# Semaphores for the interaction-row loads of the final batch block, which is handled as two half-block runs

A Trainium2 kernel in raw Bass, reviewed for correctness before it was run.

## The reference

~~~python
import numpy as np
import jax
import jax.numpy as jnp
def _softmax(x, axis=-1):
    return jax.nn.softmax(x, axis=axis)
def _gelu(x):
    return jax.nn.gelu(x, approximate=True)
def _silu(x):
    return jax.nn.silu(x)
def _sigmoid(x):
    return jax.nn.sigmoid(x)
def _layernorm(x, axis=-1, eps=1e-05):
    m = jnp.mean(x, axis=axis, keepdims=True)
    v = jnp.var(x, axis=axis, keepdims=True)
    return (x - m) / jnp.sqrt(v + eps)
def _scatter_add(tgt, idx, src, axis=0):
    return tgt.at[idx].add(src)
def _segment_sum(src, seg, n):
    return jax.ops.segment_sum(src, seg, n)
kernel_name = 'mk_dlrm_tower_d1_rec_r8_ea8353'
def setup_inputs(seed: int=0):
    np.random.seed(seed)
    _w = jnp.asarray
    def _rec_inputs():
        import jax
        import jax.numpy as jnp
        _tk = jax.random.key(seed)
        ids = jnp.stack([jax.random.randint(jax.random.fold_in(_tk, 200 + f), (2048,), 0, v, jnp.int32) for f, v in enumerate([1000, 1250, 1250, 1250, 1250, 1000, 1250, 1000, 1250, 125000, 12500, 1000, 1250, 1000, 1000, 1000, 12500, 1250, 1000, 12500, 1250, 12500, 1250, 1000, 12500, 1000])], axis=1)
        tbl_0 = 0.05 * jax.random.normal(jax.random.fold_in(_tk, 500 + 0), (1000, 128), jnp.float32)
        tbl_1 = 0.05 * jax.random.normal(jax.random.fold_in(_tk, 500 + 1), (1250, 128), jnp.float32)
        tbl_2 = 0.05 * jax.random.normal(jax.random.fold_in(_tk, 500 + 2), (1250, 128), jnp.float32)
        tbl_3 = 0.05 * jax.random.normal(jax.random.fold_in(_tk, 500 + 3), (1250, 128), jnp.float32)
        tbl_4 = 0.05 * jax.random.normal(jax.random.fold_in(_tk, 500 + 4), (1250, 128), jnp.float32)
        tbl_5 = 0.05 * jax.random.normal(jax.random.fold_in(_tk, 500 + 5), (1000, 128), jnp.float32)
        tbl_6 = 0.05 * jax.random.normal(jax.random.fold_in(_tk, 500 + 6), (1250, 128), jnp.float32)
        tbl_7 = 0.05 * jax.random.normal(jax.random.fold_in(_tk, 500 + 7), (1000, 128), jnp.float32)
        tbl_8 = 0.05 * jax.random.normal(jax.random.fold_in(_tk, 500 + 8), (1250, 128), jnp.float32)
        tbl_9 = 0.05 * jax.random.normal(jax.random.fold_in(_tk, 500 + 9), (125000, 128), jnp.float32)
        tbl_10 = 0.05 * jax.random.normal(jax.random.fold_in(_tk, 500 + 10), (12500, 128), jnp.float32)
        tbl_11 = 0.05 * jax.random.normal(jax.random.fold_in(_tk, 500 + 11), (1000, 128), jnp.float32)
        tbl_12 = 0.05 * jax.random.normal(jax.random.fold_in(_tk, 500 + 12), (1250, 128), jnp.float32)
        tbl_13 = 0.05 * jax.random.normal(jax.random.fold_in(_tk, 500 + 13), (1000, 128), jnp.float32)
        tbl_14 = 0.05 * jax.random.normal(jax.random.fold_in(_tk, 500 + 14), (1000, 128), jnp.float32)
        tbl_15 = 0.05 * jax.random.normal(jax.random.fold_in(_tk, 500 + 15), (1000, 128), jnp.float32)
        tbl_16 = 0.05 * jax.random.normal(jax.random.fold_in(_tk, 500 + 16), (12500, 128), jnp.float32)
        tbl_17 = 0.05 * jax.random.normal(jax.random.fold_in(_tk, 500 + 17), (1250, 128), jnp.float32)
        tbl_18 = 0.05 * jax.random.normal(jax.random.fold_in(_tk, 500 + 18), (1000, 128), jnp.float32)
        tbl_19 = 0.05 * jax.random.normal(jax.random.fold_in(_tk, 500 + 19), (12500, 128), jnp.float32)
        tbl_20 = 0.05 * jax.random.normal(jax.random.fold_in(_tk, 500 + 20), (1250, 128), jnp.float32)
        tbl_21 = 0.05 * jax.random.normal(jax.random.fold_in(_tk, 500 + 21), (12500, 128), jnp.float32)
        tbl_22 = 0.05 * jax.random.normal(jax.random.fold_in(_tk, 500 + 22), (1250, 128), jnp.float32)
        tbl_23 = 0.05 * jax.random.normal(jax.random.fold_in(_tk, 500 + 23), (1000, 128), jnp.float32)
        tbl_24 = 0.05 * jax.random.normal(jax.random.fold_in(_tk, 500 + 24), (12500, 128), jnp.float32)
        tbl_25 = 0.05 * jax.random.normal(jax.random.fold_in(_tk, 500 + 25), (1000, 128), jnp.float32)
        _rk = jax.random.fold_in(_tk, 7)
        r_bottom_output = -0.000520686 + 1.00062 * jax.random.normal(jax.random.fold_in(_rk, 101), (2048, 128), jnp.float32)
        W_top1 = 0.0456912 * jax.random.normal(jax.random.fold_in(_tk, 801), (479, 512), jnp.float32)
        W_top2 = 0.0441942 * jax.random.normal(jax.random.fold_in(_tk, 802), (512, 256), jnp.float32)
        W_top3 = 0.0625 * jax.random.normal(jax.random.fold_in(_tk, 803), (256, 1), jnp.float32)
        b_top1 = jnp.zeros((512,), jnp.float32)
        b_top2 = jnp.zeros((256,), jnp.float32)
        return (r_bottom_output, ids, tbl_0, tbl_1, tbl_2, tbl_3, tbl_4, tbl_5, tbl_6, tbl_7, tbl_8, tbl_9, tbl_10, tbl_11, tbl_12, tbl_13, tbl_14, tbl_15, tbl_16, tbl_17, tbl_18, tbl_19, tbl_20, tbl_21, tbl_22, tbl_23, tbl_24, tbl_25, W_top1, b_top1, W_top2, b_top2, W_top3)
    r_bottom_output, ids, tbl_0, tbl_1, tbl_2, tbl_3, tbl_4, tbl_5, tbl_6, tbl_7, tbl_8, tbl_9, tbl_10, tbl_11, tbl_12, tbl_13, tbl_14, tbl_15, tbl_16, tbl_17, tbl_18, tbl_19, tbl_20, tbl_21, tbl_22, tbl_23, tbl_24, tbl_25, W_top1, b_top1, W_top2, b_top2, W_top3 = _rec_inputs()
    def _L0_rec_setup():
        import jax, jax.numpy as jnp
        import numpy as np
        NUM_FEATURES = 27
        _TRIU_I, _TRIU_J = np.triu_indices(NUM_FEATURES, k=1)
        key = jax.random.key(seed)
        k1, k2 = jax.random.split(key)
        bottom_output = jax.random.normal(k1, (2048, 128), dtype=jnp.float32)
        embeddings = jax.random.normal(k2, (2048, 26, 128), dtype=jnp.float32)
        return {'bottom_output': bottom_output, 'embeddings': embeddings}
    _L0_rec_all = _L0_rec_setup()
    _L0_rec_in = {k: v for k, v in _L0_rec_all.items() if k in ()}
    del _L0_rec_all
    return {'r_bottom_output': r_bottom_output, 'ids': ids, 'tbl_0': tbl_0, 'tbl_1': tbl_1, 'tbl_2': tbl_2, 'tbl_3': tbl_3, 'tbl_4': tbl_4, 'tbl_5': tbl_5, 'tbl_6': tbl_6, 'tbl_7': tbl_7, 'tbl_8': tbl_8, 'tbl_9': tbl_9, 'tbl_10': tbl_10, 'tbl_11': tbl_11, 'tbl_12': tbl_12, 'tbl_13': tbl_13, 'tbl_14': tbl_14, 'tbl_15': tbl_15, 'tbl_16': tbl_16, 'tbl_17': tbl_17, 'tbl_18': tbl_18, 'tbl_19': tbl_19, 'tbl_20': tbl_20, 'tbl_21': tbl_21, 'tbl_22': tbl_22, 'tbl_23': tbl_23, 'tbl_24': tbl_24, 'tbl_25': tbl_25, 'W_top1': W_top1, 'b_top1': b_top1, 'W_top2': W_top2, 'b_top2': b_top2, 'W_top3': W_top3}
def reference(r_bottom_output, ids, tbl_0, tbl_1, tbl_2, tbl_3, tbl_4, tbl_5, tbl_6, tbl_7, tbl_8, tbl_9, tbl_10, tbl_11, tbl_12, tbl_13, tbl_14, tbl_15, tbl_16, tbl_17, tbl_18, tbl_19, tbl_20, tbl_21, tbl_22, tbl_23, tbl_24, tbl_25, W_top1, b_top1, W_top2, b_top2, W_top3):
    import jax
    import jax.numpy as jnp
    def _L0_rec_ref(bottom_output, embeddings):
        import jax, jax.numpy as jnp
        import numpy as np
        NUM_FEATURES = 27
        _TRIU_I, _TRIU_J = np.triu_indices(NUM_FEATURES, k=1)
        all_emb = jnp.concatenate([bottom_output[:, None, :], embeddings], axis=1)
        gram = jnp.einsum('bfd,bgd->bfg', all_emb, all_emb)
        return gram[:, _TRIU_I, _TRIU_J]
    e = jnp.stack([tbl_0[ids[:, 0]], tbl_1[ids[:, 1]], tbl_2[ids[:, 2]], tbl_3[ids[:, 3]], tbl_4[ids[:, 4]], tbl_5[ids[:, 5]], tbl_6[ids[:, 6]], tbl_7[ids[:, 7]], tbl_8[ids[:, 8]], tbl_9[ids[:, 9]], tbl_10[ids[:, 10]], tbl_11[ids[:, 11]], tbl_12[ids[:, 12]], tbl_13[ids[:, 13]], tbl_14[ids[:, 14]], tbl_15[ids[:, 15]], tbl_16[ids[:, 16]], tbl_17[ids[:, 17]], tbl_18[ids[:, 18]], tbl_19[ids[:, 19]], tbl_20[ids[:, 20]], tbl_21[ids[:, 21]], tbl_22[ids[:, 22]], tbl_23[ids[:, 23]], tbl_24[ids[:, 24]], tbl_25[ids[:, 25]]], axis=1)
    z = _L0_rec_ref(r_bottom_output, e)
    z = z.reshape(z.shape[0], -1)
    h = jnp.concatenate([z, r_bottom_output], axis=1)
    h = jnp.maximum(h @ W_top1 + b_top1, 0.0)
    h = jnp.maximum(h @ W_top2 + b_top2, 0.0)
    y = h @ W_top3
    return y
_drawn_inputs = setup_inputs
def setup_inputs(seed=0):
    import zlib
    import numpy as np
    out = dict(_drawn_inputs(seed))
    spreads = {'b_top1': (0.0, 0.1), 'b_top2': (0.0, 0.1)}
    factors = {}
    for name, (base, spread) in spreads.items():
        noise = np.random.default_rng([zlib.crc32(name.encode()), seed]).standard_normal(out[name].shape)
        drawn = base * np.exp(spread * noise) if base else spread * noise
        out[name] = jnp.asarray(drawn.astype(out[name].dtype))
    for name, factor in factors.items():
        out[name] = (out[name] * factor).astype(out[name].dtype)
    return out
~~~

## The kernel before

This version failed with a semaphore race:

~~~text
SemaphoreRace: SP (I-235) increments semaphore 132:pairs_in0 from 448 to 464 and is not ordered after PE (I-1855)'s wait for it >= 448, which can be met by SP (I-219) (incremented it to 400), SP (I-220) (incremented it to 416), SP (I-221) (incremented it to 432), SP (I-222) (incremented it to 448) and also by SP (I-220) (incremented it to 416), SP (I-221) (incremented it to 432), SP (I-222) (incremented it to 448) and this update: on hardware the wait may pass after either.
~~~

~~~python
from contextlib import ExitStack
import numpy as np
import concourse.bass as bass
from concourse import mybir
F32 = mybir.dt.float32
F16 = mybir.dt.float16
F32R = mybir.dt.float32r
I32 = mybir.dt.int32
ALU = mybir.AluOpType
ACT = mybir.ActivationFunctionType
P = 128
BATCH = 2048
D = 128
NTAB = 26
NF = NTAB + 1
FP = 32
TILES = BATCH // P
TB = 2
BLOCKS = TILES // TB
NB = TB * P
S = 4
Q = P // S
QB = TB * Q
UQ = 16
UNITS = Q // UQ
K = (NF - 1) // 2
FC = 9
PC = FC * K
NC = NF // FC
GW = NF + K
H1, H2 = 512, 256
V = 1000
VP = 125
VC = V // VP
SPLIT = 2
PICKED = [0, 5, 7, 11, 13, 14, 15]
X = len(PICKED)
TABLE_AT = [f for f in range(NTAB) if f not in PICKED] + PICKED
R = NF - X
ORDER = [0] + [f + 1 for f in TABLE_AT]
def cut(start, sizes, end):
    out = []
    for n in sizes:
        out.append(range(start, start + n))
        start += n
    assert start == end
    return out
ROWS = cut(0, [4, 4, 4, 4, 3, 1], R)
PICKS = cut(R, [2, 2, 2, 1], NF)
NR, NP = len(ROWS), len(PICKS)
HOT = 2
assert NP % HOT == 0
STEPS = [("gram", 1, 0), ("rows", 0, 0), ("gram", 1, 1), ("pick", 0), ("rows", 0, 1), ("pick", 1),
         ("rows", 0, 2), ("pick", 2), ("rows", 0, 3), ("pick", 3), ("rows", 0, 4), ("rows", 0, 5),
         ("dense", 1), ("gram", 0, 0), ("rows", 1, 0), ("gram", 0, 1), ("rows", 1, 1),
         ("rows", 1, 2), ("dense", 2), ("rows", 1, 3), ("rows", 1, 4), ("rows", 1, 5), ("dense", 3)]
LAST_STEPS = STEPS[:STEPS.index(("dense", 1))] + [
    ("gram", 0, 0), ("rows", 1, 0), ("gram", 0, 1), ("dense", 1), ("bottom", 0), ("rows", 1, 1), ("rows", 1, 2),
    ("dense", 2), ("rows", 1, 3), ("dense", 3), ("rows", 1, 4), ("dense", 1, 0), ("rows", 1, 5)]
GROUP_AT = {step: n for n, step in enumerate(s for s in STEPS if s[0] in ("pick", "rows"))}
GROUPS = len(GROUP_AT)
RING = 4
assert GROUPS % RING == 0
assert list(GROUP_AT) == [s for s in LAST_STEPS if s[0] in ("pick", "rows")]
FEAT_START = [min(GROUP_AT["rows", t, 0], GROUP_AT["pick", 0]) for t in range(TB)]
FEAT_END = [max(GROUP_AT["rows", t, NR - 1], GROUP_AT["pick", NP - 1]) + 1 for t in range(TB)]
ROWS_END = [GROUP_AT["rows", t, NR - 1] + 1 for t in range(TB)]
MLP = 7
RUNS = BLOCKS + 1
SP_SAMPLES, POOL_SAMPLES = (0, 1), (2, 3)
def pair_rows():
    rows = []
    for f in range(NF):
        for k in range(1, K + 1):
            a, b = sorted((ORDER[f], ORDER[(f + k) % NF]))
            rows.append(a * NF - a * (a + 1) // 2 + b - a - 1)
    return rows
def wait(eng, sem, value):
    if isinstance(value, int) and value <= 0:
        return
    eng.wait_ge(sem, value)
def tower(nc, bottom, idx_rows, idx_cols, tables, w1p, w1b, b1, w2, b2, w3, consts, out):
    with ExitStack() as ctx:
        def sb(name, shape, dt=F32):
            return ctx.enter_context(nc.sbuf_tensor(name, shape, dt))
        def sem(name):
            return ctx.enter_context(nc.semaphore(name))
        const = sb("const", [P, P + VC])
        ident = const[:, 0:P]
        w1p_sb = sb("w1p_sb", [PC, NC, H1])
        w1b_sb = sb("w1b_sb", [P, H1])
        w2_sb = sb("w2_sb", [P, H1 // P, H2])
        w3_sb = sb("w3_sb", [P, H2 // P])
        b1_sb = sb("b1_sb", [P, H1 // P])
        b2_sb = sb("b2_sb", [P, H2 // P])
        parts = sb("parts", [VP, X, SPLIT, VC, D], F32R)
        raw = [sb(f"raw{n}", [VP, VC, D]) for n in range(2)]
        idx = [sb(f"idx{t}", [P, R - 1], I32) for t in range(TB)]
        rows = [sb(f"rows{t}", [P, R, D]) for t in range(TB)]
        feat = [sb(f"feat{t}", [P, Q, S, FP]) for t in range(TB)]
        ids32 = sb("ids32", [P, X * NB], I32)
        ids16 = sb("ids16", [P, X * NB], F16)
        onehot = [sb(f"onehot{h}", [VP, VC, 2 * NB], F32R) for h in range(HOT)]
        gram = sb("gram", [P, NF, QB])
        gram_last = gram[:, :, :].rearrange("p g q -> p (g q)").rearrange("p (t g q) -> p t g q", t=TB, g=NF)
        pairs = sb("pairs", [PC, NC, S, QB])
        pairs_last = [sb(f"pairs_last{t}", [PC, NC, S, Q]) for t in range(TB)]
        botT = sb("botT", [P, S, TB, Q])
        h1 = sb("h1", [P, H1 // P, NB])
        h2 = sb("h2", [P, H2 // P, NB])
        y = sb("y", [1, BLOCKS, NB])
        scratch = nc.dram_tensor("scratch", (BLOCKS - 1, P, GW, QB), F32, kind="Internal").ap()
        scratch_last = nc.dram_tensor("scratch_last", (TB, P, GW, Q), F32, kind="Internal").ap()
        turn_ps = ctx.enter_context(nc.psum_tensor("turn_ps", [P, RING, 4, P], F32))
        gram_ps = ctx.enter_context(nc.psum_tensor("gram_ps", [P, 2, 512], F32))
        mlp_ps = ctx.enter_context(nc.psum_tensor("mlp_ps", [P, 2, 2, NB], F32))
        const_in = sem("const_in")
        weights_in = sem("weights_in")
        raw_in = [sem(f"raw_in{n}") for n in range(2)]
        split = sem("split")
        part_lo = sem("part_lo")
        pad_zero = sem("pad_zero")
        idx_in = [sem(f"idx_in{t}") for t in range(TB)]
        bottom_in = [sem(f"bottom_in{t}") for t in range(TB)]
        ids_in = sem("ids_in")
        gathered = [[sem(f"gathered{t}_{k}") for k in range(NR)] for t in range(TB)]
        tile_open = sem("tile_open")
        group_done = sem("group_done")
        group_out = sem("group_out")
        ids_fp16 = sem("ids_fp16")
        onehot_done = sem("onehot_done")
        unit_done = sem("unit_done")
        unit_out = sem("unit_out")
        gram_stored = sem("gram_stored")
        pairs_in = [sem(f"pairs_in{c}") for c in range(NC)]
        last_pairs_in = [sem(f"last_pairs_in{c}") for c in range(NC)]
        last_pairs_pool = [sem(f"last_pairs_pool{c}") for c in range(NC)]
        bot_done = sem("bot_done")
        mlp_done = sem("mlp_done")
        mlp_out = sem("mlp_out")
        y_stored = sem("y_stored")
        block = ctx.enter_context(nc.Block())
        def pair_rows_of(scratch_of, c, s):
            flat = scratch_of[s * FP:(s + 1) * FP, :, :].rearrange("f g q -> (f g) q")
            at = FC * c * (GW + 1) + 1
            return flat[at:at + FC * (GW + 1), :].rearrange("(f g) n -> f g n", g=GW + 1)[:, 0:K, :]
        def load_last_pairs(eng, samples, loaded):
            eng.wait_ge(gram_stored, 2 * 16 * RUNS)
            for c in range(NC):
                for s in samples:
                    eng.dma_start(pairs_last[TB - 1][:, c, s, :], pair_rows_of(scratch_last[TB - 1], c, s))\
                        .then_inc(loaded[c], 16)
        @block.sync
        def _(sp):
            def load_ids(b):
                wait(sp, ids_fp16, b)
                sp.dma_start(ids32[:, :], idx_cols[b].to_broadcast((P, X * NB))).then_inc(ids_in, 16)
            def load_tile(b, t):
                T = TB * b + t
                wait(sp, group_done, GROUPS * (b - 1) + ROWS_END[t])
                sp.dma_start(idx[t][:, :], idx_rows[T]).then_inc(idx_in[t], 16)
                sp.dma_start(rows[t][:, 0, :], bottom[T]).then_inc(bottom_in[t], 16)
            def store_gram(units, gram_of, scratch_of):
                sp.wait_ge(unit_out, units)
                sp.dma_start(scratch_of[:, 0:NF, :], gram_of).then_inc(gram_stored, 16)
                sp.dma_start(scratch_of[:, NF:GW, :], gram_of[:, 0:K, :]).then_inc(gram_stored, 16)
            def load_pairs(run, pairs_of, scratch_of, bottoms):
                sp.wait_ge(gram_stored, 2 * 16 * (run + 1))
                wait(sp, bot_done, bottoms)
                for c in range(NC):
                    for s in range(S):
                        sp.dma_start(pairs_of(c, s), pair_rows_of(scratch_of, c, s)).then_inc(pairs_in[c], 16)
            def store_block(b):
                store_gram(TB * UNITS * (b + 1), gram[:, :, :], scratch[b])
            def load_block(b):
                load_pairs(b, lambda c, s: pairs[:, c, s, :], scratch[b], b + 1)
            def store_y(blocks, samples, runs):
                sp.wait_ge(mlp_out, MLP * runs)
                sp.dma_start(out[:, blocks, samples], y[:, blocks, samples]).then_inc(y_stored, 16)
            def load_raw(n):
                wait(sp, part_lo, n - 1)
                sp.dma_start(raw[n % 2][:, :, :], tables[PICKED[n]].rearrange("(c p) d -> p c d", p=VP))\
                    .then_inc(raw_in[n % 2], 16)
            load_tile(0, 0)
            load_ids(0)
            sp.dma_start(const[:, :], consts).then_inc(const_in, 16)
            load_raw(0)
            load_raw(1)
            load_tile(0, 1)
            for n in range(2, X):
                load_raw(n)
            for dst, src in ((w1p_sb, w1p), (w1b_sb, w1b), (w2_sb, w2), (w3_sb, w3), (b1_sb, b1), (b2_sb, b2)):
                sp.dma_start(dst[:], src).then_inc(weights_in, 16)
            load_ids(1)
            load_tile(1, 0)
            with sp.Fori(1, BLOCKS - 1) as i:
                load_tile(i, 1)
                store_block(i - 1)
                load_ids(i + 1)
                load_block(i - 1)
                load_tile(i + 1, 0)
            load_tile(BLOCKS - 1, 1)
            store_block(BLOCKS - 2)
            load_block(BLOCKS - 2)
            for t in range(TB):
                store_gram(TB * UNITS * (BLOCKS - 1) + UNITS * (t + 1), gram_last[:, t, :, :], scratch_last[t])
                if t == 0:
                    load_pairs(BLOCKS - 1, lambda c, s: pairs_last[0][:, c, s, :], scratch_last[0], 0)
            load_last_pairs(sp, SP_SAMPLES, last_pairs_in)
            store_y(slice(0, BLOCKS - 1), slice(0, NB), BLOCKS - 1)
            store_y(slice(BLOCKS - 1, BLOCKS), slice(0, P), BLOCKS)
            store_y(slice(BLOCKS - 1, BLOCKS), slice(P, NB), RUNS)
            sp.wait_ge(y_stored, 16 * 3)
        @block.gpsimd
        def _(pool):
            def gather_tile(b, t):
                pool.wait_ge(idx_in[t], 16 * (b + 1))
                wait(pool, group_done, GROUPS * (b - 1) + ROWS_END[t])
                pool.sem_inc(tile_open, 1)
                for k, group in enumerate(ROWS):
                    for j in group:
                        if j == 0:
                            continue
                        pool.indirect_dma_start(
                            rows[t][:, j, :], None, tables[TABLE_AT[j - 1]],
                            bass.IndirectOffsetOnAxis(ap=idx[t][:, j - 1:j], axis=0)).then_inc(gathered[t][k], 16)
            for t in range(TB):
                gather_tile(0, t)
            with pool.Fori(1, BLOCKS) as i:
                for t in range(TB):
                    gather_tile(i, t)
            load_last_pairs(pool, POOL_SAMPLES, last_pairs_pool)
        @block.tensor
        def _(pe):
            def group_slot(b, n):
                wait(pe, group_out, GROUPS * b + n - RING + 1)
            def turn_rows(b, t, k):
                n = GROUP_AT["rows", t, k]
                group_slot(b, n)
                if k == 0:
                    pe.wait_ge(bottom_in[t], 16 * (b + 1))
                loads = len([j for j in ROWS[k] if j])
                pe.wait_ge(gathered[t][k], 16 * loads * (b + 1))
                for a, j in enumerate(ROWS[k]):
                    last = pe.transpose(turn_ps[:, n % RING, a, :], rows[t][:, j, :], ident)
                last.then_inc(group_done, 1)
            def pick_rows(b, g):
                n = GROUP_AT["pick", g]
                group_slot(b, n)
                pe.wait_ge(onehot_done, NP * b + g + 1)
                for a, j in enumerate(PICKS[g]):
                    x = j - R
                    if isinstance(b, int) and b == 0:
                        pe.wait_ge(part_lo, x + 1)
                    for c in range(VC):
                        for m in range(SPLIT):
                            last = pe.matmul(turn_ps[:, n % RING, 2 * a:2 * a + 2, :], parts[:, x, m, c, :],
                                             onehot[g % HOT][:, c, a * NB:(a + 1) * NB],
                                             start=(c == 0 and m == 0), stop=(c == VC - 1 and m == SPLIT - 1))
                last.then_inc(group_done, 1)
            def gram_unit(b, t, u):
                T = TB * b + t
                if u == 0:
                    pe.wait_ge(group_out, GROUPS * b + FEAT_END[t])
                wait(pe, unit_out, UNITS * T + u - 1)
                for r in range(UQ):
                    for s in range(S):
                        last = pe.matmul(gram_ps[s * FP:(s + 1) * FP, u % 2, r * NF:(r + 1) * NF],
                                         feat[t][:, u * UQ + r, s, :], feat[t][:, u * UQ + r, s, 0:NF],
                                         start=(r == 0), stop=True, skip_group_check=True)
                last.then_inc(unit_done, 1)
            def dense(run, layer, t=None):
                n = NB if t is None else P
                if layer == 1:
                    pe.wait_ge(bot_done, run + 1)
                    if t is not None:
                        pe.wait_ge(mlp_out, MLP * run)
                    if isinstance(run, int) and run == 0:
                        pe.wait_ge(weights_in, 16 * 6)
                    bot = botT[:, :, :, :].rearrange("d s t q -> d (s t q)") if t is None else botT[:, :, t, :]
                    for j in range(4):
                        pe.matmul(mlp_ps[:, j // 2, j % 2, 0:n], w1b_sb[:, j * P:(j + 1) * P], bot,
                                  start=(j % 2 == 0), stop=False, skip_group_check=True)
                    for c in range(NC):
                        if t == TB - 1:
                            pe.wait_ge(last_pairs_in[c], 16 * (S - len(POOL_SAMPLES)))
                            pe.wait_ge(last_pairs_pool[c], 16 * len(POOL_SAMPLES))
                        else:
                            pe.wait_ge(pairs_in[c], 16 * S * (run + 1))
                        chunk = pairs[:, c, :, :] if t is None else pairs_last[t][:, c, :, :]
                        for j in range(4):
                            last = pe.matmul(mlp_ps[:, j // 2, j % 2, 0:n], w1p_sb[:, c, j * P:(j + 1) * P],
                                             chunk.rearrange("p s q -> p (s q)"),
                                             start=False, stop=(c == NC - 1), skip_group_check=True)
                            if c == NC - 1:
                                last.then_inc(mlp_done, 1)
                elif layer == 2:
                    for j in range(2):
                        for c in range(4):
                            if j == 0:
                                pe.wait_ge(mlp_out, MLP * run + max(2, c + 1))
                            last = pe.matmul(mlp_ps[:, j, 0, 0:n], w2_sb[:, c, j * P:(j + 1) * P], h1[:, c, 0:n],
                                             start=(c == 0), stop=(c == 3))
                        last.then_inc(mlp_done, 1)
                else:
                    for c in range(2):
                        pe.wait_ge(mlp_out, MLP * run + 5 + c)
                        last = pe.matmul(mlp_ps[0:1, 0, 0, 0:n], w3_sb[:, c:c + 1], h2[:, c, 0:n],
                                         start=(c == 0), stop=(c == 1))
                    last.then_inc(mlp_done, 1)
            def first_block():
                for kind, *step in STEPS:
                    if kind == "pick":
                        pick_rows(0, *step)
                    elif kind == "rows":
                        turn_rows(0, *step)
                    elif kind == "gram" and step[0] == 0:
                        gram_unit(0, *step)
            def block_steps(b, steps):
                for kind, *step in steps:
                    if kind == "pick":
                        pick_rows(b, *step)
                    elif kind == "rows":
                        turn_rows(b, *step)
                    elif kind == "gram":
                        gram_unit(b - step[0], *step)
                    elif kind == "dense":
                        dense(b - 1 if len(step) == 1 else b, *step)
            pe.wait_ge(const_in, 16)
            pe.wait_ge(pad_zero, TB)
            first_block()
            with pe.Fori(1, BLOCKS - 1) as i:
                block_steps(i, STEPS)
            block_steps(BLOCKS - 1, LAST_STEPS)
            for u in range(UNITS):
                gram_unit(BLOCKS - 1, 1, u)
            for layer in (2, 3):
                dense(BLOCKS - 1, layer, 0)
            for layer in (1, 2, 3):
                dense(RUNS - 1, layer, 1)
        @block.scalar
        def _(act):
            def feat_free(b, n, t):
                if n == FEAT_START[t]:
                    wait(act, unit_done, UNITS * (TB * (b - 1) + t + 1))
                    wait(act, bot_done, b)
            def rows_copy(b, t, k):
                n, group = GROUP_AT["rows", t, k], ROWS[k]
                act.wait_ge(group_done, GROUPS * b + n + 1)
                feat_free(b, n, t)
                act.activation(feat[t][:, :, :, group.start:group.stop].rearrange("d q s f -> d f s q"),
                               turn_ps[:, n % RING, 0:len(group), :].rearrange("d f (s q) -> d f s q", s=S),
                               ACT.Copy).then_inc(group_out, 1)
            def picks_copy(b, g):
                n, group = GROUP_AT["pick", g], PICKS[g]
                bank = turn_ps[:, n % RING, 0:TB * len(group), :].rearrange("d (f t) n -> d t f n", t=TB)
                act.wait_ge(group_done, GROUPS * b + n + 1)
                for t in range(TB):
                    feat_free(b, n, t)
                    last = act.activation(feat[t][:, :, :, group.start:group.stop].rearrange("d q s f -> d f s q"),
                                          bank[:, t, :, :].rearrange("d f (s q) -> d f s q", s=S), ACT.Copy)
                last.then_inc(group_out, 1)
            def copy_group(b, kind, step):
                if kind == "rows":
                    rows_copy(b, *step)
                elif kind == "pick":
                    picks_copy(b, *step)
            def bottom_copy(run, groups, tiles):
                act.wait_ge(group_out, groups)
                for t in tiles:
                    last = act.activation(botT[:, :, t, :], feat[t][:, :, :, 0].rearrange("d q s -> d s q"), ACT.Copy)
                last.then_inc(bot_done, 1)
            def dense_copy(run, layer, t=None):
                n = NB if t is None else P
                for j in {1: range(4), 2: range(4, 6), 3: range(6, 7)}[layer]:
                    act.wait_ge(mlp_done, MLP * run + (j // 2 * 2 + 2 if layer == 1 else j + 1))
                    if layer == 1:
                        last = act.activation(h1[:, j, 0:n], mlp_ps[:, j // 2, j % 2, 0:n], ACT.Relu,
                                              bias=b1_sb[:, j:j + 1])
                    elif layer == 2:
                        last = act.activation(h2[:, j - 4, 0:n], mlp_ps[:, j - 4, 0, 0:n], ACT.Relu,
                                              bias=b2_sb[:, j - 4:j - 3])
                    elif t is None:
                        last = act.activation(y[0:1, run, :].rearrange("p (t s q) -> p s t q", s=S, t=TB),
                                              mlp_ps[0:1, 0, 0, :].rearrange("p (s t q) -> p s t q", s=S, t=TB),
                                              ACT.Copy)
                    else:
                        last = act.activation(y[0:1, BLOCKS - 1, t * P:(t + 1) * P], mlp_ps[0:1, 0, 0, 0:P], ACT.Copy)
                    last.then_inc(mlp_out, 1)
            def first_block():
                for kind, *step in STEPS:
                    copy_group(0, kind, step)
                bottom_copy(0, GROUPS, range(TB))
            def block_steps(b, steps):
                for kind, *step in steps:
                    copy_group(b, kind, step)
                    if kind == "dense":
                        dense_copy(b - 1 if len(step) == 1 else b, *step)
                    elif kind == "bottom":
                        bottom_copy(b, GROUPS * b + FEAT_END[0], step)
            first_block()
            act.wait_ge(weights_in, 16 * 6)
            with act.Fori(1, BLOCKS - 1) as i:
                block_steps(i, STEPS)
                bottom_copy(i, GROUPS * (i + 1), range(TB))
            block_steps(BLOCKS - 1, LAST_STEPS)
            bottom_copy(RUNS - 1, GROUPS * BLOCKS, (1,))
            for layer in (2, 3):
                dense_copy(BLOCKS - 1, layer, 0)
            for layer in (1, 2, 3):
                dense_copy(RUNS - 1, layer, 1)
        @block.vector
        def _(dve):
            def ids_convert(b):
                dve.wait_ge(ids_in, 16 * (b + 1))
                wait(dve, onehot_done, NP * b)
                dve.tensor_copy(ids16[:, :], ids32[:, :]).then_inc(ids_fp16, 1)
            def onehots(b, g):
                group = PICKS[g]
                if g == 0:
                    dve.wait_ge(ids_fp16, b + 1)
                if g < HOT:
                    wait(dve, group_done, GROUPS * (b - 1) + GROUP_AT["pick", g + NP - HOT] + 1)
                else:
                    dve.wait_ge(group_done, GROUPS * b + GROUP_AT["pick", g - HOT] + 1)
                for c in range(VC):
                    last = dve.tensor_scalar(onehot[g % HOT][:, c, 0:len(group) * NB],
                                             ids16[0:VP, (group.start - R) * NB:(group.stop - R) * NB],
                                             const[0:VP, P + c:P + c + 1], None, ALU.is_equal)
                last.then_inc(onehot_done, 1)
            def gram_copy(T, t, gram_of):
                if t == 0:
                    wait(dve, gram_stored, 16 * T)
                for u in range(UNITS):
                    dve.wait_ge(unit_done, UNITS * T + u + 1)
                    dve.tensor_copy(gram_of[:, :, u * UQ:(u + 1) * UQ].rearrange("p g q -> p q g"),
                                    gram_ps[:, u % 2, 0:UQ * NF].rearrange("p (q g) -> p q g", g=NF))\
                       .then_inc(unit_out, 1)
            for t in range(TB):
                dve.memset(feat[t][:, :, :, NF:FP], 0.0).then_inc(pad_zero, 1)
            dve.wait_ge(const_in, 16)
            def cut_table(n):
                whole = raw[n % 2]
                dve.wait_ge(raw_in[n % 2], 16 * (n // 2 + 1))
                dve.tensor_copy(parts[:, n, 0, :, :], whole[:, :, :]).then_inc(split, 1)
                dve.wait_ge(split, n + 1)
                dve.tensor_tensor(parts[:, n, 1, :, :], whole[:, :, :], parts[:, n, 0, :, :], ALU.subtract)\
                   .then_inc(part_lo, 1)
            ids_convert(0)
            for g in range(NP):
                onehots(0, g)
                for j in PICKS[g]:
                    cut_table(j - R)
            gram_copy(0, 0, gram[:, :, 0:Q])
            with dve.Fori(1, BLOCKS - 1) as i:
                ids_convert(i)
                for g in range(HOT):
                    onehots(i, g)
                gram_copy(2 * i - 1, 1, gram[:, :, Q:QB])
                for g in range(HOT, NP):
                    onehots(i, g)
                gram_copy(2 * i, 0, gram[:, :, 0:Q])
            ids_convert(BLOCKS - 1)
            for g in range(HOT):
                onehots(BLOCKS - 1, g)
            gram_copy(TILES - 3, 1, gram[:, :, Q:QB])
            for g in range(HOT, NP):
                onehots(BLOCKS - 1, g)
            for t in range(TB):
                gram_copy(TILES - TB + t, t, gram_last[:, t, :, :])
def kernel(**inputs):
    import concourse.bacc as bacc
    from concourse.bass_utils import run_bass_kernel_spmd
    nc = bacc.Bacc("TRN2", target_bir_lowering=False, num_devices=1)
    arrays = {}
    def given(name, a):
        a = np.ascontiguousarray(a)
        arrays[name] = a
        return nc.dram_tensor(name, a.shape, mybir.dt.from_np(a.dtype), kind="ExternalInput").ap()
    ids = np.asarray(inputs["ids"])
    w1 = np.asarray(inputs["W_top1"])
    npairs = NF * K
    bottom = given("bottom", np.asarray(inputs["r_bottom_output"]).reshape(TILES, P, D))
    idx_rows = given("idx_rows", ids[:, TABLE_AT[:R - 1]].reshape(TILES, P, R - 1))
    idx_cols = given("idx_cols", ids[:, PICKED].reshape(BLOCKS, NB, X).transpose(0, 2, 1).reshape(BLOCKS, 1, X * NB))
    tables = [given(f"tbl_{f}", inputs[f"tbl_{f}"]) for f in range(NTAB)]
    w1p = given("w1p", w1[pair_rows()].reshape(NC, PC, H1).transpose(1, 0, 2))
    w1b = given("w1b", w1[npairs:])
    b1 = given("b1", np.asarray(inputs["b_top1"]).reshape(H1 // P, P).T)
    w2 = given("w2", np.asarray(inputs["W_top2"]).reshape(H1 // P, P, H2).transpose(1, 0, 2))
    b2 = given("b2", np.asarray(inputs["b_top2"]).reshape(H2 // P, P).T)
    w3 = given("w3", np.asarray(inputs["W_top3"]).reshape(H2 // P, P).T)
    consts = np.zeros((P, P + VC), np.float32)
    consts[:, 0:P] = np.eye(P)
    consts[:, P:] = np.arange(P)[:, None] + VP * np.arange(VC)[None, :]
    consts = given("consts", consts)
    out = nc.dram_tensor("out", (1, BLOCKS, NB), F32, kind="ExternalOutput").ap()
    tower(nc, bottom, idx_rows, idx_cols, tables, w1p, w1b, b1, w2, b2, w3, consts, out)
    r = run_bass_kernel_spmd(nc, [arrays], core_ids=[0])
    return r.results[0]["out"].reshape(BATCH, 1)
~~~

## The change

The last block of 256 samples is processed as two 128-sample tiles. The loads of the first tile's interaction rows used to count on `pairs_in`, the semaphores of the whole-block loads. A load could therefore add to a count on which the tensor engine still waited for the block before. The change gives each of the two tiles its own `last_pairs_in[t][c]`, passes the semaphore list into `load_pairs`, and makes `dense` wait on the list that belongs to its run.

~~~diff
--- before.py
+++ after.py
@@ -132,9 +132,9 @@
         unit_done = sem("unit_done")
         unit_out = sem("unit_out")
         gram_stored = sem("gram_stored")
         pairs_in = [sem(f"pairs_in{c}") for c in range(NC)]
-        last_pairs_in = [sem(f"last_pairs_in{c}") for c in range(NC)]
+        last_pairs_in = [[sem(f"last_pairs_in{t}_{c}") for c in range(NC)] for t in range(TB)]
         last_pairs_pool = [sem(f"last_pairs_pool{c}") for c in range(NC)]
         bot_done = sem("bot_done")
         mlp_done = sem("mlp_done")
         mlp_out = sem("mlp_out")
@@ -163,18 +163,18 @@
             def store_gram(units, gram_of, scratch_of):
                 sp.wait_ge(unit_out, units)
                 sp.dma_start(scratch_of[:, 0:NF, :], gram_of).then_inc(gram_stored, 16)
                 sp.dma_start(scratch_of[:, NF:GW, :], gram_of[:, 0:K, :]).then_inc(gram_stored, 16)
-            def load_pairs(run, pairs_of, scratch_of, bottoms):
+            def load_pairs(run, pairs_of, scratch_of, bottoms, loaded):
                 sp.wait_ge(gram_stored, 2 * 16 * (run + 1))
                 wait(sp, bot_done, bottoms)
                 for c in range(NC):
                     for s in range(S):
-                        sp.dma_start(pairs_of(c, s), pair_rows_of(scratch_of, c, s)).then_inc(pairs_in[c], 16)
+                        sp.dma_start(pairs_of(c, s), pair_rows_of(scratch_of, c, s)).then_inc(loaded[c], 16)
             def store_block(b):
                 store_gram(TB * UNITS * (b + 1), gram[:, :, :], scratch[b])
             def load_block(b):
-                load_pairs(b, lambda c, s: pairs[:, c, s, :], scratch[b], b + 1)
+                load_pairs(b, lambda c, s: pairs[:, c, s, :], scratch[b], b + 1, pairs_in)
             def store_y(blocks, samples, runs):
                 sp.wait_ge(mlp_out, MLP * runs)
                 sp.dma_start(out[:, blocks, samples], y[:, blocks, samples]).then_inc(y_stored, 16)
             def load_raw(n):
@@ -204,10 +204,11 @@
             load_block(BLOCKS - 2)
             for t in range(TB):
                 store_gram(TB * UNITS * (BLOCKS - 1) + UNITS * (t + 1), gram_last[:, t, :, :], scratch_last[t])
                 if t == 0:
-                    load_pairs(BLOCKS - 1, lambda c, s: pairs_last[0][:, c, s, :], scratch_last[0], 0)
-            load_last_pairs(sp, SP_SAMPLES, last_pairs_in)
+                    load_pairs(BLOCKS - 1, lambda c, s: pairs_last[0][:, c, s, :], scratch_last[0], 0,
+                               last_pairs_in[0])
+            load_last_pairs(sp, SP_SAMPLES, last_pairs_in[1])
             store_y(slice(0, BLOCKS - 1), slice(0, NB), BLOCKS - 1)
             store_y(slice(BLOCKS - 1, BLOCKS), slice(0, P), BLOCKS)
             store_y(slice(BLOCKS - 1, BLOCKS), slice(P, NB), RUNS)
             sp.wait_ge(y_stored, 16 * 3)
@@ -281,13 +282,15 @@
                     for j in range(4):
                         pe.matmul(mlp_ps[:, j // 2, j % 2, 0:n], w1b_sb[:, j * P:(j + 1) * P], bot,
                                   start=(j % 2 == 0), stop=False, skip_group_check=True)
                     for c in range(NC):
-                        if t == TB - 1:
-                            pe.wait_ge(last_pairs_in[c], 16 * (S - len(POOL_SAMPLES)))
+                        if t is None:
+                            pe.wait_ge(pairs_in[c], 16 * S * (run + 1))
+                        elif t == 0:
+                            pe.wait_ge(last_pairs_in[0][c], 16 * S)
+                        else:
+                            pe.wait_ge(last_pairs_in[1][c], 16 * len(SP_SAMPLES))
                             pe.wait_ge(last_pairs_pool[c], 16 * len(POOL_SAMPLES))
-                        else:
-                            pe.wait_ge(pairs_in[c], 16 * S * (run + 1))
                         chunk = pairs[:, c, :, :] if t is None else pairs_last[t][:, c, :, :]
                         for j in range(4):
                             last = pe.matmul(mlp_ps[:, j // 2, j % 2, 0:n], w1p_sb[:, c, j * P:(j + 1) * P],
                                              chunk.rearrange("p s q -> p (s q)"),
~~~

## The check

The check is the build for the chip, then a run in the instruction-level simulator with its race detector on. The run must end, and the outputs must be finite and agree with the reference within bounds. The ways it can end:

A. it passes
B. a data race: two accesses to the same memory (SBUF, PSUM or DRAM) that nothing orders, a PSUM bank conflict among them
C. a semaphore race: a wait that different increments can meet, or an increment or clear that is not ordered with a wait and can change what the wait sees
D. deadlock or hang: instructions wait on each other for ever, whether the build finds the cycle, the simulator stops, or the run times out
E. NaN or inf turns up in an output or on the way
F. wrong values: finite, but they differ from the reference by more than the check allows
G. a read of memory that was never written or still holds another tile's data, or an access out of bounds
H. the build refuses the kernel: no space, an operand or instruction that the hardware rules do not allow, or a check of the builder such as low-precision accumulation
I. the chip stops the program with an error

## The review, before the run

The reported race was on `pairs_in`. Seven whole-block runs add 64 each, which gives 448, and the eighth run's loads took the count to 464 while PE could still be waiting for 448.

**Changed counts**
- `pairs_in[c]` now receives only runs 0 to 6: 7 × 4 × 16 = 448. PE waits for `16 * S * (run + 1)`, at most 448, and nothing increments afterwards.
- Within the loop, `load_block(b)` first waits for `bot_done` ≥ b+1. `bottom_copy(b)` follows ACT's `dense_copy(b-1, ...)`, which follows PE's wait for run b-1. The increments of run b are therefore ordered after that wait. The same chain protects the reuse of `pairs`.
- `last_pairs_in[0][c]` gets four SP loads, 64, and the wait is `16 * S` = 64.
- `last_pairs_in[1][c]` gets samples 0 and 1 from SP, 32, and the wait is 32. `last_pairs_pool[c]` gets samples 2 and 3 from Pool, again 32 against 32. Each of these semaphores has one batch and one wait for all of it.
- Both callers of `load_pairs` pass the new argument. The branches for `t is None`, `t == 0` and the remaining case choose the matching buffer.

**Other DMA semaphores in the tail**
- `gram_stored` reaches 224 after block 6, 256 after last tile 0 and 288 after last tile 1.
- DVE's wait for 224 precedes its copies. Those copies raise `unit_out` to 30, which SP needs before the stores to 256.
- SP itself waits for 256 in `load_pairs` before it issues the stores to 288. SP and Pool wait for 288, the final value.
- `y_stored` gets three increments against one wait for 48.
- `bot_done`, `mlp_out`, `unit_out` and `mlp_done` are each incremented by one in-order engine. The loop already uses such run-ahead waits, and the earlier run reached the tail with them.

**Deadlock**
- PE and ACT follow the same `LAST_STEPS`. `dense(7, 1, 0)` needs `bot_done` ≥ 8, from the step `("bottom", 0)`, and `mlp_out` ≥ 49, from `dense_copy(6, 3)`. Both come earlier on ACT.
- It also needs the tile 0 loads. Those need `unit_out` ≥ 30, from gram units that PE issued before `dense(6, 1)`.
- SP issues the tile 0 loads before it waits for `unit_out` ≥ 32, so nothing circular arises.
- The slot wait for group 15 is `group_out` ≥ 124, which is group 11, copied earlier.

**Buffers and PSUM**
- `gram_last` aliases `gram`. DVE's wait for 224 means both stores of block 6 have finished reading. The two tile halves are contiguous and disjoint (864 elements each).
- `botT` for tile 0 is rewritten after `dense_copy(6, 1)`, so `dense(6, 1)` has finished reading it. Tile 1 is rewritten after `dense_copy(7, 1, 0)`.
- In `mlp_ps`, j = 0 and 2 carry the start flag and clear their bank's bits. j = 1 and 3 then overwrite clear bits. This matches the zero-region rule on the Trainium skill's PSUM page, and nothing clears bits again before the group ends.
- PE enters `mlp_ps` for the half runs only at `mlp_out` 49 and 56. Layer 2 waits for both copies of a bank before it reuses that bank.
- `y[7, 0:128]` is stored while ACT may write `y[7, 128:256]`. The bytes are disjoint.

**Indices and numerics**
- The row `f*40 + f + k` reaches at most column 39 of `GW` = 40. The last slice ends at row 1108 of 1280.
- Half-run columns are `(s q)` in `botT`, `pairs_last` and `y`, which is sample order within the tile.
- `pair_rows` matches the chunk layout (f, k).
- The high and low F32R parts restore the picked rows to near fp32. Padded features are zeroed, so no partition of `gram` is unwritten.

**Build**
Three more semaphores bring the kernel's own count to about 48. The report numbers `pairs_in0` as 132, so the last stays far below 256. No shape or buffer changed.

The place that deserves the least trust is the end of the last block, after the point of the earlier report. There `dense(7, 2..3, 0)` and `dense(8, 1..3, 1)` may never have been checked. The counts above close for each of them.

A 0.87, B 0.03, C 0.04, D 0.015, E 0.005, F 0.025, G 0.005, H 0.008, I 0.002

Forecast: A

## The result

The version passed the check.

## Why

The earlier report decides what had to change. Runs 0 to 6 raise `pairs_in[c]` to 7 × 64 = 448. The first of the old run 7 loads raised the same semaphore to 464. SP was held there only by `sp.wait_ge(gram_stored, 2 * 16 * (run + 1))`, because `wait(sp, bot_done, bottoms)` does nothing for 0. In `LAST_STEPS` both gram units of tile 0 come before `("dense", 1)`. Their store could therefore finish while PE still had its wait for 448 ahead of it.

**`pairs_in`.** Only `load_block` now passes it, so 448 is its last value. In each earlier run, `bot_done` holds the loads back. `bottom_copy(b)` follows ACT's copies of run b-1, and those follow PE's wait for run b-1.

**`last_pairs_in[0]`.** It gets four loads, 64, against `pe.wait_ge(last_pairs_in[0][c], 16 * S)`. Had PE's wait stayed on `pairs_in` with `16 * S * (run + 1)`, it would have asked for 512 from a count that stops at 448, and PE would have hung (not run).

**`last_pairs_in[1]` and `last_pairs_pool`.** Each gets two loads, 32, and each wait is for 32. A wait of `16 * S` on either would never be met (not run).

**`gram_stored`.** The count goes 224, 256, 288. DVE's wait for 224 comes before the copies that raise `unit_out` to 30. SP needs that 30 before it stores tile 0. SP itself waits for 256 before the stores to 288, and 288 is final. The same wait for 224 protects `gram`, which `gram_last` overlays: 224 is the sum of all fourteen earlier store DMAs.

**`bot_done` and `botT`.** `dense(6, 1)` waits for 7. The step to 8 follows `dense_copy(6, 1)` on ACT, so PE has passed that wait and finished reading tile 0's part of `botT`. The step to 9 follows `dense_copy(7, 1, 0)` in the same way.

**`mlp_ps`.** The half runs enter at `mlp_out` 49 and 56, after the previous run's last copy. Within a run, layer 2 starts only after both copies of bank 0, and turns to bank 1 after all four.

**Not settled.** The pass does not show that the two tiles need separate lists. Tile 1's loads need `gram_stored` at 288, so they need gram units that PE issues after its tile 0 wait. One list with waits for 64 and 96 looks ordered as well (not run). What the first report proves is only that tile 0's loads could not stay on `pairs_in` ordered as they were. How close the values came to the bounds is not shown.

## On a chip

No chip run is shown, so speed and the values on silicon stay open. The Trainium skill's page "DMA: Bandwidth & Descriptors" says that increments of DMAs in flight on one semaphore can fill each other's count. By the code, each wait on `last_pairs_in` and `last_pairs_pool` asks for everything its semaphore will ever receive, so that hazard is closed there.

## The review in hindsight

The forecast was right. The deciding step was to total each semaphore of the pair loads over the whole program: 448, 64, 32 and 32, each equal to the last wait on it. The review then followed `gram_stored` through 224, 256 and 288, where the same kind of race could have sat.

One step rested partly on thin ground. For `bot_done`, `mlp_out`, `unit_out` and `mlp_done` it argued from one in-order engine, which the code bears out, and from the earlier run having "reached the tail with them". A run that stopped at its first reported race vouches for little after that point, and the review says as much about the half runs. For `bot_done` a direct chain existed: the increment to 8 follows `dense_copy(6, 1)`, which follows PE's wait for 7.

It also did not ask whether splitting the list by tile was necessary. That had no bearing on the forecast.

## What to carry to other kernels

When a loop's DMA semaphore is used again by a special last trip, check whether the loop's ordering wait still applies there; here passing 0 for `bottoms` had removed it. For each DMA semaphore, list the batches and find the chain that orders each batch's first increment after every wait on the batch before, or after all the increments of that earlier batch. Where there is no chain, give the batch its own semaphore, change the wait's semaphore and its count together, and check separately that the buffer the batch writes is free. Wait for the full sum, any earlier batches on the same semaphore included, since a partial DMA count does not say which data has landed.
